# A change to a kernel

A Trainium2 kernel in raw Bass for eight cores. Each change is traced through the code before it is run; then its result is given, and at the end why.

## The inputs

From the reference program:

~~~python
kernel_name = 'mk_seq_postln_d1_jaxref_1024_a2efdd'
def setup_inputs(seed: int = 0):
    np.random.seed(seed)
    _w = jnp.asarray
    def _L0_attn_setup():
        import jax, jax.numpy as jnp
        import numpy as np
        B, T, D, H = (64, 512, 1024, 1024)
        key = jax.random.key(seed)
        k1, k2, k3 = jax.random.split(key, 3)
        scale = 0.02
        return {'x': jax.random.normal(k1, (B, T, D), dtype=jnp.float32), 'Wi': jax.random.normal(k2, (H, D), dtype=jnp.float32) * scale, 'bi': jnp.zeros((H,), dtype=jnp.float32), 'Wh': jax.random.normal(k3, (H, H), dtype=jnp.float32) * scale, 'bh': jnp.zeros((H,), dtype=jnp.float32)}
    _L0_attn_in = _L0_attn_setup()
    def _L0_ffn_setup():
        import jax, jax.numpy as jnp
        import numpy as np
        TOP_K = 4
        N_GROUP = 4
        TOPK_GROUP = 2
        ROUTED_SCALING = 1.0
        def _route(x_flat, gate_weight, e_bias):
            T = x_flat.shape[0]
            E = gate_weight.shape[0]
            logits = jnp.einsum('th,eh->te', x_flat, gate_weight)
            scores = jax.nn.sigmoid(logits)
            scores_for_choice = scores + e_bias[None, :]
            grp = scores_for_choice.reshape(T, N_GROUP, E // N_GROUP)
            top2, _ = jax.lax.top_k(grp, 2)
            group_scores = top2.sum(axis=-1)
            _, group_idx = jax.lax.top_k(group_scores, TOPK_GROUP)
            group_mask = jax.nn.one_hot(group_idx, N_GROUP, dtype=scores.dtype).sum(axis=1)
            score_mask = jnp.repeat(group_mask, E // N_GROUP, axis=1)
            tmp_scores = jnp.where(score_mask > 0, scores_for_choice, 0.0)
            _, topk_idx = jax.lax.top_k(tmp_scores, TOP_K)
            topk_weight = jnp.take_along_axis(scores, topk_idx, axis=1)
            denom = topk_weight.sum(axis=-1, keepdims=True) + 1e-20
            topk_weight = topk_weight / denom * ROUTED_SCALING
            return (topk_idx, topk_weight)
        key = jax.random.key(seed)
        k1, k2, k3, k4, k5 = jax.random.split(key, 5)
        B, S, H, I, E = (1, 2048, 1024, 512, 16)
        hidden_states = jax.random.normal(k1, (B, S, H), dtype=jnp.float32)
        gate_weight = jax.random.normal(k2, (E, H), dtype=jnp.float32) * (1.0 / np.sqrt(H))
        e_bias = jnp.zeros((E,), dtype=jnp.float32)
        gate_proj = jax.random.normal(k3, (E, I, H), dtype=jnp.float32) * 0.02
        up_proj = jax.random.normal(k4, (E, I, H), dtype=jnp.float32) * 0.02
        down_proj = jax.random.normal(k5, (E, H, I), dtype=jnp.float32) * 0.02
        return {'hidden_states': hidden_states, 'gate_weight': gate_weight, 'e_bias': e_bias, 'gate_proj': gate_proj, 'up_proj': up_proj, 'down_proj': down_proj}
    _L0_ffn_in = _L0_ffn_setup()
    _d = {
        "L0_attn_x": _L0_attn_in["x"],
        "L0_attn_Wi": _L0_attn_in["Wi"],
        "L0_attn_bi": _L0_attn_in["bi"],
        "L0_attn_Wh": _L0_attn_in["Wh"],
        "L0_attn_bh": _L0_attn_in["bh"],
        "L0_ffn_gate_weight": _L0_ffn_in["gate_weight"],
        "L0_ffn_e_bias": _L0_ffn_in["e_bias"],
        "L0_ffn_gate_proj": _L0_ffn_in["gate_proj"],
        "L0_ffn_up_proj": _L0_ffn_in["up_proj"],
        "L0_ffn_down_proj": _L0_ffn_in["down_proj"],
    }
    _x0 = _d["L0_attn_x"]
    _d["L0_attn_x"] = jax.random.normal(jax.random.fold_in(jax.random.key(seed), 1), (8, 2048, 1024), dtype=_x0.dtype)
    del _x0
    return _d
~~~

## The kernel

This version passes the check below. Parts that the changes do not touch are left out, as marked.

~~~python
import numpy as np
from contextlib import ExitStack
import concourse.bass as bass
import concourse.mybir as mybir
from concourse.bass_utils import run_bass_kernel_spmd
F32 = mybir.dt.float32
F16 = mybir.dt.float16
I32 = mybir.dt.int32
AF = mybir.ActivationFunctionType
OP = mybir.AluOpType
AX = mybir.AxisListType
D = 1024
T = 2048
NE = 16
II = 512
KC = D // 128
BIG = 65536.0
NT = 256
NTILE = T // NT
NSUB = T // 128
HR = 512
NP = 24
NS = 3
PSZ = 8192
FEAT = np.arange(D).reshape(4, 8, 32).transpose(1, 0, 2).reshape(D)
class Lane:
    def __init__(self, gen):
        self.gen = gen
        self.due = next(gen, None)
    def go(self, now):
        if self.due is None or self.due > now:
            return False
        self.due = next(self.gen, None)
        return True
def build_nc():
    nc = bass.Bass("TRN2", target_bir_lowering=False)
    x_fm = nc.dram_tensor("x_fm", [D, T], F32, kind="ExternalInput")
    wiT = nc.dram_tensor("wiT", [D, D], F32, kind="ExternalInput")
    whT = nc.dram_tensor("whT", [D, D], F32, kind="ExternalInput")
    b_in = nc.dram_tensor("b_in", [2, D], F32, kind="ExternalInput")
    gwT = nc.dram_tensor("gwT", [D, NE], F32, kind="ExternalInput")
    ebias = nc.dram_tensor("ebias", [1, NE], F32, kind="ExternalInput")
    moe_w = nc.dram_tensor("moe_w", [NP, 128, PSZ], F32, kind="ExternalInput")
    ident = nc.dram_tensor("ident", [128, 128], F16, kind="ExternalInput")
    invD_in = nc.dram_tensor("invD_in", [128, 128], F16, kind="ExternalInput")
    cidx_in = nc.dram_tensor("cidx_in", [128, 36], F32, kind="ExternalInput")
    w16 = nc.dram_tensor("w16", [NP, 128, PSZ], F16, kind="Internal")
    outT = nc.dram_tensor("outT", [D, T], F32, kind="ExternalOutput")
    es = ExitStack()
    with es:
        def sb(name, shape, dt):
            return es.enter_context(nc.sbuf_tensor(name, shape, dt))
        def psum(name):
            return es.enter_context(nc.psum_tensor(name, [128, 512], F32))
        def sem(name):
            return es.enter_context(nc.semaphore(name))
        id_sb = sb("id_sb", [128, 128], F16)
        invD_sb = sb("invD_sb", [128, 128], F16)
        cidx = sb("cidx", [128, 36], F32)
        eb_bc = sb("eb_bc", [128, NE], F32)
        gwT16 = sb("gwT16", [128, KC * NE], F16)
        bi_bc = sb("bi_bc", [128, 256], F32)
        warm = sb("warm", [128, 1], F32)
        wiT16 = sb("wiT16", [128, KC * D], F16)
        whT16 = sb("whT16", [128, KC * D], F16)
        x16 = [sb(f"x16_{i}", [128, KC * NT], F16) for i in range(2)]
        xi = [sb(f"xi{i}", [128, 256], F32) for i in range(2)]
        hist = sb("hist", [128, KC * HR], F16)
        h0 = sb("h0", [128, KC], F16)
        zt = [sb(f"zt{i}", [128, 128], F32) for i in range(2)]
        ru = [sb(f"ru{i}", [128, KC * NT], F32) for i in range(3)]
        u16 = [sb(f"u16_{i}", [128, KC * NT], F16) for i in range(2)]
        r16s = sb("r16s", [128, KC * 128], F16)
        r2s = sb("r2s", [128, KC * 128], F16)
        st_sb = sb("st_sb", [128, 256], F32)
        m2_sb = sb("m2_sb", [128, 128], F32)
        rs_sb = sb("rs_sb", [128, 128], F32)
        r16b = sb("r16b", [128, KC * NT], F16)
        r2b = sb("r2b", [128, KC * NT], F16)
        st2_sb = sb("st2_sb", [128, 512], F32)
        m22_sb = sb("m22_sb", [128, 256], F32)
# ... lines 82 to 84 left out
        R = [sb(f"rtR{i}", [128, 16], F32) for i in range(4)]
        G = [sb(f"rtG{i}", [128, 4], F32) for i in range(3)]
        H = [sb(f"rtH{i}", [128, 1], F32) for i in range(2)]
        comb16 = sb("comb16", [128, NE], F16)
        wbc = [sb(f"wbc{i}", [128, NE * NT], F16) for i in range(2)]
        s1 = [sb(f"s1_{i}", [128, NT], F32) for i in range(4)]
        s1w = [sb(f"s1w{i}", [128, NT], F32) for i in range(4)]
        act16 = sb("act16", [128, 64 * NT], F16)
        wsl = [sb(f"wsl{i}", [128, PSZ], F16) for i in range(NS)]
        zp = [psum(f"z{i}") for i in range(3)]
        xps = psum("xps")
        mps = psum("mps")
        pp = [psum(f"pp{i}") for i in range(3)]
        s_cst, s_wi, s_wh, s_gw, s_bias = sem("cst"), sem("wi"), sem("wh"), sem("gw"), sem("bias")
        s_x16 = [sem(f"x16l{i}") for i in range(2)]
        s_xl = [sem(f"xl{i}") for i in range(2)]
        s_cast = [sem(f"cast{i}") for i in range(NP)]
        s_wl = [sem(f"wl{i}") for i in range(NS)]
        s_h0, s_z, s_ta, s_tb, s_ha, s_hb = sem("h0r"), sem("z"), sem("ta"), sem("tb"), sem("ha"), sem("hb")
        s_xp, s_xi, s_xs, s_z0 = sem("xp"), sem("xi"), sem("xs"), sem("z0")
        s_m, s_mev = sem("m"), sem("mev")
        s_pr, s_r2 = sem("pr"), sem("r2")
        s_vc, s_rs, s_sub, s_un, s_u16, s_cb = sem("vc"), sem("rs"), sem("sub"), sem("un"), sem("u16r"), sem("cb")
        s_gu, s_sl, s_sw, s_act, s_dn, s_y = sem("gu"), sem("sl"), sem("sw"), sem("act"), sem("dn"), sem("y")
        s_p2, s_rs2, s_sub2, s_o, s_out = sem("p2"), sem("rs2"), sem("sub2"), sem("o"), sem("out")
        def cols(t, cc, n, lo, w, width):
            return bass.AP(t, cc * width + lo, [[t.shape[1], 128], [width, n], [1, w]])
        def rep(t, n, lo, w):
            return bass.AP(t, lo, [[t.shape[1], 128], [0, n], [1, w]])
        def h_chunk(t, b):
            if t == 0:
                return bass.AP(h0, b, [[KC, 128], [0, 32]])
            return bass.AP(hist, b * HR + (t - 1) % HR, [[KC * HR, 128], [0, 32]])
        unit_at, dn_at, st_at, lg_at, wb_at, ln2_at = {}, {}, {}, {}, {}, {}
        m_of = {}
        span = {}
        with nc.Block() as blk:
            @blk.tensor
            def _(te):
                def xi_mm(n, kc):
                    j = n // 8
                    for g in range(4):
                        mi = te.matmul(out=xps[32 * g:32 * g + 32, 0:256],
                                       lhsT=x16[j % 2][:, kc * NT + 32 * (n % 8): kc * NT + 32 * (n % 8) + 32],
                                       rhs=wiT16[:, kc * D + 256 * g: kc * D + 256 * (g + 1)],
                                       start=(kc == 0), stop=(kc == KC - 1),
                                       tile_position=(0, 32 * g), skip_group_check=True)
                        if kc == 0 and g == 0 and n > 0:
                            mi._wait_ge(s_xi, n)
                    if kc == KC - 1:
                        mi.then_inc(s_xp, 1)
                now = 0
                def moe():
                    for k in range(NTILE):
                        for q in range(64):
                            e, ic = divmod(q, 4)
                            n = NP * k + e
                            for half in range(2):
                                for kc in range(KC):
                                    yield (NT * (k + 1) + L_TILE if q == 0 and half == 0 and kc == 0 else 0)
                                    if half == 0 and kc == 0:
                                        if q == 0:
                                            te.wait_ge(s_u16, 4 * (k + 1))
                                        if ic == 0:
                                            te.wait_ge(s_wl[n % NS], 16 * (n // NS + 1))
                                    mi = te.matmul(out=pp[q % 3][:, NT * half:NT * (half + 1)],
                                                   lhsT=wsl[n % NS][:, 4096 * half + II * kc + 128 * ic:
                                                                    4096 * half + II * kc + 128 * (ic + 1)],
                                                   rhs=u16[k % 2][:, NT * kc:NT * (kc + 1)],
                                                   start=(kc == 0), stop=(kc == KC - 1), skip_group_check=True)
                                    if half == 0 and kc == 0:
                                        if q >= 3:
                                            mi._wait_ge(s_act, 64 * k + q - 2)
                                        elif k > 0:
                                            mi._wait_ge(s_y, 8 * (k - 1) + 6 + q)
                            mi.then_inc(s_gu, 1)
                            unit_at[k, q] = now
                        for h in range(KC):
                            n = NP * k + 16 + h
                            for i in range(64):
                                yield 0
                                if i == 0:
                                    te.wait_ge(s_wl[n % NS], 16 * (n // NS + 1))
                                mi = te.matmul(out=pp[(h + 1) % 3][:, 0:NT], lhsT=wsl[n % NS][:, 128 * i:128 * (i + 1)],
                                               rhs=act16[:, NT * i:NT * (i + 1)],
                                               start=(i == 0), stop=(i == 63), skip_group_check=True)
                                if h == 0 and i == 0:
                                    mi._wait_ge(s_act, 64 * k + 62)
                                elif h == 0 and i >= 62:
                                    mi._wait_ge(s_act, 64 * k + i + 1)
                                elif h >= 3 and i == 0:
                                    mi._wait_ge(s_y, 8 * k + h - 2)
                            mi.then_inc(s_dn, 1)
                            dn_at[k, h] = now
                def small():
                    m = 0
                    for k in range(NTILE):
                        for half in range(2):
                            j = 2 * k + half
                            s0 = 128 * (j + 1)
                            for kc in range(KC):
                                for src, lo in ((r16s, 0), (r2s, 128)):
                                    yield s0 + L_ST
                                    if kc == 0 and lo == 0:
                                        te.wait_ge(s_r2, j + 1)
                                    mi = te.matmul(out=mps[:, lo:lo + 128], lhsT=invD_sb[:, :],
                                                   rhs=src[:, 128 * kc:128 * (kc + 1)],
                                                   start=(kc == 0 and lo == 0), stop=(kc == KC - 1),
                                                   skip_group_check=True)
                                    if kc == 0 and lo == 0 and m > 0:
                                        mi._wait_ge(s_mev, m)
                            mi.then_inc(s_m, 1)
                            m_of["st", j] = m
                            m += 1
                            st_at[j] = now
                            for kc in range(KC):
                                yield s0 + L_LG
                                if kc == 0:
                                    te.wait_ge(s_u16, 2 * (j + 1))
                                mi = te.matmul(out=mps[:, 0:NE],
                                               lhsT=u16[k % 2][:, NT * kc + 128 * half: NT * kc + 128 * (half + 1)],
                                               rhs=gwT16[:, NE * kc:NE * (kc + 1)],
                                               start=(kc == 0), stop=(kc == KC - 1), skip_group_check=True)
                                if kc == 0:
                                    mi._wait_ge(s_mev, m)
                            mi.then_inc(s_m, 1)
                            m_of["lg", j] = m
                            m += 1
                            lg_at[j] = now
                            for w in range(4):
                                for i in range(4):
                                    yield s0 + L_WB + 2 * w
                                    if w == 0 and i == 0:
                                        te.wait_ge(s_cb, j + 1)
                                    mi = te.matmul(out=mps[:, 128 * i:128 * (i + 1)],
                                                   lhsT=bass.AP(comb16, 4 * w + i, [[NE, 128], [0, 128]]),
                                                   rhs=id_sb[:, :], start=True, stop=True, skip_group_check=True)
                                    if i == 0:
                                        mi._wait_ge(s_mev, m)
                                mi.then_inc(s_m, 1)
                                m_of["wb", j, w] = m
                                m += 1
                                wb_at[j, w] = now
                        if k > 0:
                            yield from ln2(k - 1, m, NT * (k + 1) + L_TILE + L_LN2)
                            m += 1
                    yield from ln2(NTILE - 1, m, 10 ** 6)
                def ln2(k, m, due):
                    for kc in range(KC):
                        for src, lo in ((r16b, 0), (r2b, NT)):
                            yield due
                            assert (k, KC - 1) in dn_at
                            if kc == 0 and lo == 0:
                                te.wait_ge(s_mev, m)
                            mi = te.matmul(out=mps[:, lo:lo + NT], lhsT=invD_sb[:, :],
                                           rhs=src[:, NT * kc:NT * (kc + 1)],
                                           start=(kc == 0 and lo == 0), stop=(kc == KC - 1), skip_group_check=True)
                            if lo == 0:
                                mi._wait_ge(s_p2, 8 * k + kc + 1)
                    mi.then_inc(s_m, 1)
                    m_of["st2", k] = m
                    ln2_at[k] = now
                te.wait_ge(s_cst, 16 * 12)
                te.wait_ge(s_wi, 16)
                for kc in range(KC):
                    if kc == 0:
                        te.wait_ge(s_x16[0], 16)
                    xi_mm(0, kc)
                te.wait_ge(s_wh, 16)
                te.wait_ge(s_gw, 16)
                te.wait_ge(s_h0, 1)
                for i in range(3):
                    for g in range(4):
                        mi = te.matmul(out=zp[i][32 * g:32 * g + 32, 0:256], lhsT=h_chunk(0, 0),
                                       rhs=whT16[:, 0:256], start=True, stop=False,
                                       tile_position=(0, 32 * g), skip_group_check=True)
# ... lines 261 to 263 left out
                while now < T or main.due is not None or side.due is not None:
                    if now < T:
                        t = now
                        for b in range(KC):
                            for g in range(4):
                                mi = te.matmul(out=zp[t % 3][32 * g:32 * g + 32, 0:256],
# ... lines 270 to 272 left out
                                               skip_group_check=True)
                                if t == 0 and b == 0 and g == 0:
                                    mi._wait_ge(s_xs, 1)
                                if t > 0 and b == 0 and g == 0:
                                    mi._wait_ge(s_ha, t)
                                if t > 0 and b == 4 and g == 0:
                                    mi._wait_ge(s_hb, t)
                        mi.then_inc(s_z, 1)
                        n = t // 32 + 1
                        if n < T // 32 and 8 <= t % 32 < 16:
                            if n % 8 == 0 and t % 32 == 8:
                                te.wait_ge(s_x16[(n // 8) % 2], 16 * (n // 16 + 1))
                            xi_mm(n, t % 32 - 8)
                    room += FILL if now < T else FILL_END
                    while room > 0:
                        if side.go(now):
                            room -= 0.5
                        elif main.go(now):
                            room -= 1.0
                        else:
                            room = 0.0
                    if main.due is None and side.due == 10 ** 6:
                        while side.due is not None:
                            side.go(10 ** 6)
                    now += 1
                span["steps"] = now
            @blk.scalar
            def _(sc):
                def silu():
                    for k in range(NTILE):
                        for q in range(64):
                            yield unit_at[k, q] + 1
                            sc.activation(out=s1[q % 4][:, :], in_=pp[q % 3][:, 0:NT],
                                          func=AF.Silu)._wait_ge(s_gu, 64 * k + q + 1).then_inc(s_sl, 1)
                def evac():
                    for k in range(NTILE):
                        for half in range(2):
                            j = 2 * k + half
                            yield st_at[j] + 1
                            sc.activation(out=st_sb[:, :], in_=mps[:, 0:256], func=AF.Copy
                                          )._wait_ge(s_m, m_of["st", j] + 1).then_inc(s_mev, 1)
                            for p in range(2):
                                yield lg_at[j] - 4 + 2 * p
                                sc.activation(out=cols(u16[k % 2], 4 * p, 4, 128 * half, 128, NT),
                                              in_=cols(ru[k % 3], 4 * p, 4, 128 * half, 128, NT),
                                              func=AF.Copy)._wait_ge(s_un, 2 * j + p + 1).then_inc(s_u16, 1)
                            yield lg_at[j] + 1
                            sc.activation(out=th_sb[:, :], in_=mps[:, 0:NE], func=AF.Tanh, scale=0.5
                                          )._wait_ge(s_m, m_of["lg", j] + 1).then_inc(s_mev, 1)
                            for w in range(4):
                                yield wb_at[j, w] + 1
                                sc.activation(out=cols(wbc[k % 2], 4 * w, 4, 128 * half, 128, NT),
                                              in_=mps[:, :].rearrange("p (e t) -> p e t", e=4),
                                              func=AF.Copy)._wait_ge(s_m, m_of["wb", j, w] + 1).then_inc(s_mev, 1)
                        if k > 0:
                            yield from evac2(k - 1)
                    yield from evac2(NTILE - 1)
                def evac2(k):
                    yield ln2_at[k] + 1
                    sc.activation(out=st2_sb[:, :], in_=mps[:, :], func=AF.Copy
                                  )._wait_ge(s_m, m_of["st2", k] + 1).then_inc(s_mev, 1)
                sc.activation(out=warm[:, :], in_=warm[:, :], func=AF.Silu)._wait_ge(s_h0, 1)
                main, side = Lane(silu()), Lane(evac())
                now = 0
                while now < T or main.due is not None or side.due is not None:
                    if now < T:
                        t = now
                        sc.activation(out=bass.AP(hist, t % HR, [[KC * HR, 128], [HR, 4]]),
                                      in_=bass.AP(zt[0], 0, [[128, 128], [32, 4]]),
                                      func=AF.Tanh)._wait_ge(s_ta, t + 1).then_inc(s_ha, 1)
                        sc.activation(out=bass.AP(hist, 4 * HR + t % HR, [[KC * HR, 128], [HR, 4]]),
                                      in_=bass.AP(zt[1], 0, [[128, 128], [32, 4]]),
                                      func=AF.Tanh)._wait_ge(s_tb, t + 1).then_inc(s_hb, 1)
                        main.go(now) or side.go(now)
                    else:
                        main.go(now)
                        side.go(now)
                    now += 1
            @blk.vector
            def _(v):
                vc = 0
                def xi_out():
                    for n in range(1, T // 32):
                        yield 32 * (n - 1) + 17
                        v.tensor_tensor(out=xi[n % 2][:, :], in0=xps[:, 0:256], in1=bi_bc[:, :],
                                        op=OP.add)._wait_ge(s_xp, n + 1).then_inc(s_xi, 1)
                def moe():
                    for k in range(NTILE):
                        for q in range(64):
                            yield unit_at[k, q] + 2
                            v.tensor_tensor(out=act16[:, NT * q:NT * (q + 1)], in0=pp[q % 3][:, NT:2 * NT],
                                            in1=s1w[q % 4][:, :], op=OP.mult
                                            )._wait_ge(s_sw, 64 * k + q + 1).then_inc(s_act, 1)
                        for h in range(KC):
                            yield dn_at[k, h] + 1
                            v.tensor_tensor(out=ru[k % 3][:, NT * h:NT * (h + 1)], in0=pp[(h + 1) % 3][:, 0:NT],
                                            in1=ru[k % 3][:, NT * h:NT * (h + 1)], op=OP.add
                                            )._wait_ge(s_dn, 8 * k + h + 1).then_inc(s_y, 1)
                def ln1():
                    for k in range(NTILE):
# ... lines 373 to 397 left out
                def tick():
                    nonlocal vc
                    vc += 1
                def rsqrt(var, y, w, s_last, per):
                    def done(i):
                        i._wait_ge(s_vc, vc).then_inc(s_vc, 1)
                        tick()
# ... lines 405 to 424 left out
                def route(j):
                    def done(i):
                        i._wait_ge(s_vc, vc).then_inc(s_vc, 1)
                        tick()
# ... lines 429 to 474 left out
                    ts(out=comb16[:, :], in0=R[2][:, :], scalar1=H[1][:, 0:1], scalar2=None,
                       op0=OP.mult)._wait_ge(s_vc, vc).then_inc(s_cb, 1)
                def ln2():
                    for k in range(NTILE):
                        yield ln2_at[k] + 2
                        v.tensor_tensor(out=m22_sb[:, :], in0=st2_sb[:, 0:NT], in1=st2_sb[:, 0:NT], op=OP.mult
                                        )._wait_ge(s_mev, m_of["st2", k] + 1).then_inc(s_vc, 1)
                        tick()
                        v.scalar_tensor_tensor(out=m22_sb[:, :], in0=st2_sb[:, NT:2 * NT], scalar=1e-5, in1=m22_sb[:, :],
                                               op0=OP.add, op1=OP.subtract
                                        )._wait_ge(s_vc, vc).then_inc(s_vc, 1)
                        tick()
                        yield from rsqrt(m22_sb, rs2_sb, st2_sb[:, NT:2 * NT], s_rs2, 2)
                        for p in range(4):
                            yield 0
                            a = cols(ru[k % 3], 2 * p, 2, 0, NT, NT)
                            v.tensor_tensor(out=a, in0=a, in1=rep(st2_sb, 2, 0, NT),
                                            op=OP.subtract).then_inc(s_sub2, 1)
                        for p in range(4):
                            yield 0
                            a = cols(ru[k % 3], 2 * p, 2, 0, NT, NT)
                            if p == 0:
                                v.wait_ge(s_rs2, k + 1)
                            v.tensor_tensor(out=a, in0=a, in1=rep(rs2_sb, 2, 0, NT),
                                            op=OP.mult)._wait_ge(s_sub2, 4 * k + p + 1).then_inc(s_o, 1)
                v.memset(warm[:], 0.0)
                v.memset(h0[:], 0.0).then_inc(s_h0, 1)
                v.wait_ge(s_cst, 16 * 12)
                v.tensor_tensor(out=bi_bc[:], in0=bi_bc[:, :], in1=rs2_sb[:, :], op=OP.add).then_inc(s_bias, 1)
                v.wait_ge(s_bias, 1)
                v.tensor_tensor(out=xi[0][:, :], in0=xps[:, 0:256], in1=bi_bc[:, :],
                                op=OP.add)._wait_ge(s_xp, 1).then_inc(s_xi, 1)
                def seed(t):
                    return v.stream_shuffle(out=zp[t % 3][:, 0:256], in_=xi[(t // 32) % 2][:, :], mask=[t % 32] * 32)
                v.wait_ge(s_z0, 1)
                seed(0)._wait_ge(s_xi, 1).then_inc(s_xs, 1)
                seed(1)
                xil, main, side, fin = Lane(xi_out()), Lane(moe()), Lane(ln1()), Lane(ln2())
                now = 0
                while now < T or main.due is not None or side.due is not None or fin.due is not None:
                    if now < T:
                        t = now
                        v.transpose(out=zt[0][:, :], in_=zp[t % 3][:, 0:128])._wait_ge(s_z, t + 1).then_inc(s_ta, 1)
                        v.transpose(out=zt[1][:, :], in_=zp[t % 3][:, 128:256]).then_inc(s_tb, 1)
                        if t + 2 < T:
                            seed(t + 2)
                        main.go(now) or xil.go(now) or side.go(now) or fin.go(now)
                    else:
                        main.go(now)
                        side.go(now)
                        fin.go(now)
                    now += 1
            @blk.gpsimd
            def _(gp):
                x_v = x_fm[:].rearrange("(c p) t -> p c t", p=128)
                def load_x16(j):
                    gp.dma_start(out=x16[j % 2][:].rearrange("p (c t) -> p c t", c=KC),
                                 in_=x_v[:, :, NT * j:NT * (j + 1)]).then_inc(s_x16[j % 2], 16)
                def load_x(j):
                    k, half = divmod(j, 2)
                    if k >= 3 and half == 0:
                        gp.wait_ge(s_out, 16 * (k - 2))
                    gp.dma_start(out=cols(ru[k % 3], 0, KC, 128 * half, 128, NT),
                                 in_=x_v[:, :, 128 * j:128 * (j + 1)]).then_inc(s_xl[j % 2], 16)
                def resid():
                    for j in range(NSUB):
                        k, half = divmod(j, 2)
                        a = cols(ru[k % 3], 0, KC, 128 * half, 128, NT)
                        yield 128 * (j + 1)
                        gp.wait_ge(s_xl[j % 2], 16 * (j // 2 + 1))
                        gp.wait_ge(s_ha, 128 * (j + 1))
                        gp.tensor_tensor(out=a, in0=a, in1=cols(hist, 0, KC, (128 * j) % HR, 128, HR),
                                         op=OP.add)._wait_ge(s_hb, 128 * (j + 1)).then_inc(s_pr, 1)
                        yield 0
                        gp.tensor_copy(out=r16s[:, :].rearrange("p (c t) -> p c t", c=KC), in_=a
                                       )._wait_ge(s_pr, j + 1)
                        yield 0
                        gp.tensor_tensor(out=r2s[:, :].rearrange("p (c t) -> p c t", c=KC), in0=a, in1=a,
                                         op=OP.mult).then_inc(s_r2, 1)
                        yield 0
                        if j + 1 < NSUB:
                            load_x(j + 1)
                        if half == 1 and k + 2 < NTILE:
                            gp.wait_ge(s_xp, 8 * k + 8)
                            load_x16(k + 2)
                def moe():
                    for k in range(NTILE):
                        for q in range(64):
                            e = q // 4
                            yield unit_at[k, q] + 1
                            gp.tensor_tensor(out=s1w[q % 4][:, :], in0=s1[q % 4][:, :],
                                             in1=wbc[k % 2][:, NT * e:NT * (e + 1)], op=OP.mult
                                             )._wait_ge(s_sl, 64 * k + q + 1).then_inc(s_sw, 1)
                        for h in range(KC):
                            yield dn_at[k, h] + 1
                            a = ru[k % 3][:, NT * h:NT * (h + 1)]
                            gp.tensor_copy(out=r16b[:, NT * h:NT * (h + 1)], in_=a)._wait_ge(s_y, 8 * k + h + 1)
                            gp.tensor_tensor(out=r2b[:, NT * h:NT * (h + 1)], in0=a, in1=a,
                                             op=OP.mult).then_inc(s_p2, 1)
                def casts():
                    for i in range(NP):
                        yield CAST_EVERY * i
                        if i > 0:
                            gp.wait_ge(s_ha, CAST_EVERY * i)
                        gp.dma_start(out=w16[i], in_=moe_w[i]).then_inc(s_cast[i], 16)
                load_x16(0)
                gp.dma_start(out=wiT16[:].rearrange("p (c n) -> p c n", c=KC),
                             in_=wiT[:].rearrange("(c p) n -> p c n", p=128)).then_inc(s_wi, 16)
                gp.dma_start(out=whT16[:].rearrange("p (c n) -> p c n", c=KC),
                             in_=whT[:].rearrange("(c p) n -> p c n", p=128)).then_inc(s_wh, 16)
                gp.dma_start(out=gwT16[:].rearrange("p (c n) -> p c n", c=KC),
                             in_=gwT[:].rearrange("(c p) n -> p c n", p=128)).then_inc(s_gw, 16)
                load_x(0)
                load_x16(1)
                main, side, fin = Lane(moe()), Lane(resid()), Lane(casts())
                now = 0
                while main.due is not None or side.due is not None or fin.due is not None:
                    main.go(now)
                    side.go(now)
                    fin.go(now)
                    now += 1
            @blk.sync
            def _(sync):
                out_v = outT[:].rearrange("(c p) t -> p c t", p=128)
                def store(k):
                    sync.wait_ge(s_o, 4 * (k + 1))
                    sync.dma_start(out=out_v[:, :, NT * k:NT * (k + 1)],
                                   in_=ru[k % 3][:].rearrange("p (c t) -> p c t", c=KC)).then_inc(s_out, 16)
                for dst, srcap in ((id_sb, ident), (invD_sb, invD_in), (cidx, cidx_in)):
                    sync.dma_start(out=dst[:], in_=srcap[:]).then_inc(s_cst, 16)
                sync.dma_start(out=eb_bc[:], in_=bass.AP(ebias, 0, [[0, 128], [1, NE]])).then_inc(s_cst, 16)
                for g in range(4):
                    for row, dst in ((0, bi_bc), (1, rs2_sb)):
                        sync.dma_start(out=dst[32 * g:32 * (g + 1), :],
                                       in_=bass.AP(b_in, row * D + 256 * g, [[0, 32], [1, 256]])
                                       ).then_inc(s_cst, 16)
                for n in range(NP * NTILE):
                    k, i = divmod(n, NP)
                    if k == 0:
                        sync.wait_ge(s_cast[i], 16)
                    if n >= NS:
                        k0, i0 = divmod(n - NS, NP)
                        if i0 < 16:
                            sync.wait_ge(s_gu, 64 * k0 + 4 * (i0 + 1))
                        else:
                            sync.wait_ge(s_dn, 8 * k0 + i0 - 15)
                    sync.dma_start(out=wsl[n % NS][:, :], in_=w16[i]).then_inc(s_wl[n % NS], 16)
                    if k > 0 and i == 12:
                        store(k - 1)
                store(NTILE - 1)
                sync.wait_ge(s_out, 16 * NTILE)
    return nc
L_ST = 8
L_LG = 36
L_WB = 62
L_TILE = 74
L_LN2 = 24
CAST_EVERY = 18
FILL = 6.25
FILL_END = 16.0
def _host_consts():
    p16 = np.arange(16)
    row = np.concatenate([p16 % 4 - BIG, np.arange(4) - BIG, p16 - BIG]).astype(np.float32)
    return dict(ident=np.eye(128, dtype=np.float16),
                invD_in=np.full((128, 128), 1.0 / D, np.float16),
                cidx_in=np.ascontiguousarray(np.tile(row, (128, 1))))
# ... lines 641 to 644 left out
    gp = np.asarray(L0_ffn_gate_proj, np.float32)[:, :, FEAT]
# ... lines 646 to 648 left out
    for half, w in ((0, gp), (1, up)):
# ... lines 650 to 676 left out
~~~

## The check

Each version is built for the chip and then run in the instruction-level simulator with its race detector on. The run must end, and the outputs must be finite and agree with the reference within bounds. A version can fail by a data race, a semaphore race, a deadlock, NaN or inf, wrong values, a read of memory that it has not written, or a refusal by the build. The simulator fills memory that was never written with NaN and refuses most reads of bytes that still belong to an earlier tile. The race detector takes semaphore waits and drains, with what follows from them, as order. Queue order serves between TensorE's matmuls and transposes, except in the row-tile case below; on another engine it does not order a compute instruction's write after an earlier compute instruction's read, whatever the distance. It also counts as data races, when nothing orders them, two engines on one PSUM bank and 32-partition quadrant, reads included; two matmuls from different row tiles of one tiling mode into one bank and quadrant; and two Pool instructions in which different Q7 cores both read or both write the same 16 partitions, the cores being counted from each operand's start partition. A wait on an engine's compute instruction covers its earlier compute instructions. Most reads of SBUF or PSUM bytes last written under another tensor's name are refused, padding included.

## Change 1, to the kernel above

~~~diff
--- before.py
+++ after.py
@@ -15,6 +15,7 @@
 II = 512
 KC = D // 128
 BIG = 65536.0
+NBLK = T // 32
 NT = 256
 NTILE = T // NT
 NSUB = T // 128
@@ -45,6 +46,7 @@
     invD_in = nc.dram_tensor("invD_in", [128, 128], F16, kind="ExternalInput")
     cidx_in = nc.dram_tensor("cidx_in", [128, 36], F32, kind="ExternalInput")
     w16 = nc.dram_tensor("w16", [NP, 128, PSZ], F16, kind="Internal")
+    xid = nc.dram_tensor("xid", [NBLK, 128, 256], F32, kind="Internal")
     outT = nc.dram_tensor("outT", [D, T], F32, kind="ExternalOutput")
     es = ExitStack()
     with es:
@@ -64,7 +66,8 @@
         wiT16 = sb("wiT16", [128, KC * D], F16)
         whT16 = sb("whT16", [128, KC * D], F16)
         x16 = [sb(f"x16_{i}", [128, KC * NT], F16) for i in range(2)]
-        xi = [sb(f"xi{i}", [128, 256], F32) for i in range(2)]
+        xi = [sb(f"xi{i}", [128, 256], F32) for i in range(3)]
+        xo = [sb(f"xo{i}", [128, 256], F32) for i in range(2)]
         hist = sb("hist", [128, KC * HR], F16)
         h0 = sb("h0", [128, KC], F16)
         zt = [sb(f"zt{i}", [128, 128], F32) for i in range(2)]
@@ -90,7 +93,7 @@
         s1 = [sb(f"s1_{i}", [128, NT], F32) for i in range(4)]
         s1w = [sb(f"s1w{i}", [128, NT], F32) for i in range(4)]
         act16 = sb("act16", [128, 64 * NT], F16)
-        wsl = [sb(f"wsl{i}", [128, PSZ], F16) for i in range(NS)]
+        wsl = [sb(f"wsl{i}", [128, PSZ], F16) for i in range(NS - 1)] + [wiT16]
         zp = [psum(f"z{i}") for i in range(3)]
         xps = psum("xps")
         mps = psum("mps")
@@ -102,6 +105,8 @@
         s_wl = [sem(f"wl{i}") for i in range(NS)]
         s_h0, s_z, s_ta, s_tb, s_ha, s_hb = sem("h0r"), sem("z"), sem("ta"), sem("tb"), sem("ha"), sem("hb")
         s_xp, s_xi, s_xs, s_z0 = sem("xp"), sem("xi"), sem("xs"), sem("z0")
+        s_xst = [sem(f"xst{i}") for i in range(2)]
+        s_xr = [sem(f"xr{i}") for i in range(3)]
         s_m, s_mev = sem("m"), sem("mev")
         s_pr, s_r2 = sem("pr"), sem("r2")
         s_vc, s_rs, s_sub, s_un, s_u16, s_cb = sem("vc"), sem("rs"), sem("sub"), sem("un"), sem("u16r"), sem("cb")
@@ -176,7 +181,9 @@
                                     mi._wait_ge(s_y, 8 * k + h - 2)
                             mi.then_inc(s_dn, 1)
                             dn_at[k, h] = now
+                m_step = -2
                 def small():
+                    nonlocal m_step
                     m = 0
                     for k in range(NTILE):
                         for half in range(2):
@@ -184,7 +191,7 @@
                             s0 = 128 * (j + 1)
                             for kc in range(KC):
                                 for src, lo in ((r16s, 0), (r2s, 128)):
-                                    yield s0 + L_ST
+                                    yield max(s0 + L_ST, m_step + 2)
                                     if kc == 0 and lo == 0:
                                         te.wait_ge(s_r2, j + 1)
                                     mi = te.matmul(out=mps[:, lo:lo + 128], lhsT=invD_sb[:, :],
@@ -196,9 +203,9 @@
                             mi.then_inc(s_m, 1)
                             m_of["st", j] = m
                             m += 1
-                            st_at[j] = now
+                            st_at[j] = m_step = now
                             for kc in range(KC):
-                                yield s0 + L_LG
+                                yield st_at[j] + L_LG
                                 if kc == 0:
                                     te.wait_ge(s_u16, 2 * (j + 1))
                                 mi = te.matmul(out=mps[:, 0:NE],
@@ -210,10 +217,10 @@
                             mi.then_inc(s_m, 1)
                             m_of["lg", j] = m
                             m += 1
-                            lg_at[j] = now
+                            lg_at[j] = m_step = now
                             for w in range(4):
                                 for i in range(4):
-                                    yield s0 + L_WB + 2 * w
+                                    yield max(lg_at[j] + L_WB, m_step + 2 if i == 0 else 0)
                                     if w == 0 and i == 0:
                                         te.wait_ge(s_cb, j + 1)
                                     mi = te.matmul(out=mps[:, 128 * i:128 * (i + 1)],
@@ -224,15 +231,18 @@
                                 mi.then_inc(s_m, 1)
                                 m_of["wb", j, w] = m
                                 m += 1
-                                wb_at[j, w] = now
+                                wb_at[j, w] = m_step = now
                         if k > 0:
-                            yield from ln2(k - 1, m, NT * (k + 1) + L_TILE + L_LN2)
+                            while (k - 1, KC - 1) not in dn_at:
+                                yield now + 2
+                            yield from ln2(k - 1, m, dn_at[k - 1, KC - 1] + L_LN2)
                             m += 1
                     yield from ln2(NTILE - 1, m, 10 ** 6)
                 def ln2(k, m, due):
+                    nonlocal m_step
                     for kc in range(KC):
                         for src, lo in ((r16b, 0), (r2b, NT)):
-                            yield due
+                            yield max(due, m_step + 2 if kc == 0 and lo == 0 else 0)
                             assert (k, KC - 1) in dn_at
                             if kc == 0 and lo == 0:
                                 te.wait_ge(s_mev, m)
@@ -243,7 +253,7 @@
                                 mi._wait_ge(s_p2, 8 * k + kc + 1)
                     mi.then_inc(s_m, 1)
                     m_of["st2", k] = m
-                    ln2_at[k] = now
+                    ln2_at[k] = m_step = now
                 te.wait_ge(s_cst, 16 * 12)
                 te.wait_ge(s_wi, 16)
                 for kc in range(KC):
@@ -278,11 +288,12 @@
                                 if t > 0 and b == 4 and g == 0:
                                     mi._wait_ge(s_hb, t)
                         mi.then_inc(s_z, 1)
-                        n = t // 32 + 1
-                        if n < T // 32 and 8 <= t % 32 < 16:
-                            if n % 8 == 0 and t % 32 == 8:
+                        n = t // XI_STEPS + 1
+                        if n < NBLK:
+                            if n % 8 == 0 and t % XI_STEPS == 0:
                                 te.wait_ge(s_x16[(n // 8) % 2], 16 * (n // 16 + 1))
-                            xi_mm(n, t % 32 - 8)
+                            for kc in range(KC * (t % XI_STEPS) // XI_STEPS, KC * (t % XI_STEPS + 1) // XI_STEPS):
+                                xi_mm(n, kc)
                     room += FILL if now < T else FILL_END
                     while room > 0:
                         if side.go(now):
@@ -291,7 +302,7 @@
                             room -= 1.0
                         else:
                             room = 0.0
-                    if main.due is None and side.due == 10 ** 6:
+                    if main.due is None and side.due is not None and side.due >= 10 ** 6:
                         while side.due is not None:
                             side.go(10 ** 6)
                     now += 1
@@ -352,9 +363,11 @@
             def _(v):
                 vc = 0
                 def xi_out():
-                    for n in range(1, T // 32):
-                        yield 32 * (n - 1) + 17
-                        v.tensor_tensor(out=xi[n % 2][:, :], in0=xps[:, 0:256], in1=bi_bc[:, :],
+                    for n in range(1, NBLK):
+                        yield XI_STEPS * n
+                        if n > 2:
+                            v.wait_ge(s_xst[n % 2], 16 * ((n - 1) // 2))
+                        v.tensor_tensor(out=xo[n % 2][:, :], in0=xps[:, 0:256], in1=bi_bc[:, :],
                                         op=OP.add)._wait_ge(s_xp, n + 1).then_inc(s_xi, 1)
                 def moe():
                     for k in range(NTILE):
@@ -505,7 +518,10 @@
                 v.tensor_tensor(out=xi[0][:, :], in0=xps[:, 0:256], in1=bi_bc[:, :],
                                 op=OP.add)._wait_ge(s_xp, 1).then_inc(s_xi, 1)
                 def seed(t):
-                    return v.stream_shuffle(out=zp[t % 3][:, 0:256], in_=xi[(t // 32) % 2][:, :], mask=[t % 32] * 32)
+                    n = t // 32
+                    if t % 32 == 0 and n > 0:
+                        v.wait_ge(s_xr[n % 3], 16 * ((n + 2) // 3 if n % 3 else n // 3))
+                    return v.stream_shuffle(out=zp[t % 3][:, 0:256], in_=xi[n % 3][:, :], mask=[t % 32] * 32)
                 v.wait_ge(s_z0, 1)
                 seed(0)._wait_ge(s_xi, 1).then_inc(s_xs, 1)
                 seed(1)
@@ -518,7 +534,7 @@
                         v.transpose(out=zt[1][:, :], in_=zp[t % 3][:, 128:256]).then_inc(s_tb, 1)
                         if t + 2 < T:
                             seed(t + 2)
-                        main.go(now) or xil.go(now) or side.go(now) or fin.go(now)
+                        xil.go(now) or main.go(now) or side.go(now) or fin.go(now)
                     else:
                         main.go(now)
                         side.go(now)
@@ -554,9 +570,6 @@
                         yield 0
                         if j + 1 < NSUB:
                             load_x(j + 1)
-                        if half == 1 and k + 2 < NTILE:
-                            gp.wait_ge(s_xp, 8 * k + 8)
-                            load_x16(k + 2)
                 def moe():
                     for k in range(NTILE):
                         for q in range(64):
@@ -573,10 +586,18 @@
                                              op=OP.mult).then_inc(s_p2, 1)
                 def casts():
                     for i in range(NP):
-                        yield CAST_EVERY * i
-                        if i > 0:
-                            gp.wait_ge(s_ha, CAST_EVERY * i)
+                        yield CAST_FROM + CAST_EVERY * i
+                        gp.wait_ge(s_ha, CAST_FROM + CAST_EVERY * i)
                         gp.dma_start(out=w16[i], in_=moe_w[i]).then_inc(s_cast[i], 16)
+                def xloads():
+                    yield CAST_FROM
+                    gp.wait_ge(s_ha, CAST_FROM)
+                    load_x16(1)
+                    load_x(0)
+                    for j in range(2, T // 256):
+                        yield XI_STEPS * 8 * (j - 1) + 2
+                        gp.wait_ge(s_xp, 8 * (j - 1))
+                        load_x16(j)
                 load_x16(0)
                 gp.dma_start(out=wiT16[:].rearrange("p (c n) -> p c n", c=KC),
                              in_=wiT[:].rearrange("(c p) n -> p c n", p=128)).then_inc(s_wi, 16)
@@ -584,11 +605,10 @@
                              in_=whT[:].rearrange("(c p) n -> p c n", p=128)).then_inc(s_wh, 16)
                 gp.dma_start(out=gwT16[:].rearrange("p (c n) -> p c n", c=KC),
                              in_=gwT[:].rearrange("(c p) n -> p c n", p=128)).then_inc(s_gw, 16)
-                load_x(0)
-                load_x16(1)
-                main, side, fin = Lane(moe()), Lane(resid()), Lane(casts())
+                main, side, fin, xl = Lane(moe()), Lane(resid()), Lane(casts()), Lane(xloads())
                 now = 0
-                while main.due is not None or side.due is not None or fin.due is not None:
+                while main.due is not None or side.due is not None:
+                    xl.go(now)
                     main.go(now)
                     side.go(now)
                     fin.go(now)
@@ -608,29 +628,57 @@
                         sync.dma_start(out=dst[32 * g:32 * (g + 1), :],
                                        in_=bass.AP(b_in, row * D + 256 * g, [[0, 32], [1, 256]])
                                        ).then_inc(s_cst, 16)
-                for n in range(NP * NTILE):
-                    k, i = divmod(n, NP)
-                    if k == 0:
-                        sync.wait_ge(s_cast[i], 16)
-                    if n >= NS:
-                        k0, i0 = divmod(n - NS, NP)
-                        if i0 < 16:
-                            sync.wait_ge(s_gu, 64 * k0 + 4 * (i0 + 1))
+                def weights():
+                    for n in range(NP * NTILE):
+                        k, i = divmod(n, NP)
+                        if n >= NS:
+                            k0, i0 = divmod(n - NS, NP)
+                            yield unit_at[k0, 4 * i0 + 3] if i0 < 16 else dn_at[k0, i0 - 16]
+                            if i0 < 16:
+                                sync.wait_ge(s_gu, 64 * k0 + 4 * (i0 + 1))
+                            else:
+                                sync.wait_ge(s_dn, 8 * k0 + i0 - 15)
                         else:
-                            sync.wait_ge(s_dn, 8 * k0 + i0 - 15)
-                    sync.dma_start(out=wsl[n % NS][:, :], in_=w16[i]).then_inc(s_wl[n % NS], 16)
-                    if k > 0 and i == 12:
-                        store(k - 1)
+                            yield CAST_FROM + CAST_EVERY * i + 16
+                        if n == NS - 1:
+                            yield XI_STEPS * NBLK
+                            sync.wait_ge(s_xp, NBLK)
+                        if k == 0:
+                            sync.wait_ge(s_cast[i], 16)
+                        sync.dma_start(out=wsl[n % NS][:, :], in_=w16[i]).then_inc(s_wl[n % NS], 16)
+                        if k > 0 and i == 12:
+                            store(k - 1)
+                def xi_store():
+                    for n in range(1, NBLK):
+                        yield XI_STEPS * n + 1
+                        sync.wait_ge(s_xi, n + 1)
+                        sync.dma_start(out=xid[n], in_=xo[n % 2][:, :]).then_inc(s_xst[n % 2], 16)
+                def xi_load():
+                    for n in range(1, NBLK):
+                        yield max(32 * (n - 2), XI_STEPS * n + 3)
+                        if n > 2:
+                            sync.wait_ge(s_ha, 32 * (n - 2))
+                        sync.wait_ge(s_xst[n % 2], 16 * ((n + 1) // 2))
+                        sync.dma_start(out=xi[n % 3][:, :], in_=xid[n]).then_inc(s_xr[n % 3], 16)
+                wts, xst, xld = Lane(weights()), Lane(xi_store()), Lane(xi_load())
+                now = 0
+                while wts.due is not None:
+                    xst.go(now)
+                    xld.go(now)
+                    wts.go(now)
+                    now += 1
                 store(NTILE - 1)
                 sync.wait_ge(s_out, 16 * NTILE)
     return nc
 L_ST = 8
-L_LG = 36
-L_WB = 62
-L_TILE = 74
-L_LN2 = 24
-CAST_EVERY = 18
-FILL = 6.25
+L_LG = 27
+L_WB = 27
+L_TILE = 70
+L_LN2 = 14
+XI_STEPS = 4
+CAST_FROM = 4
+CAST_EVERY = 13
+FILL = 6.0
 FILL_END = 16.0
 def _host_consts():
     p16 = np.arange(16)
~~~

### Trace

1. Hunks in order.
- `NBLK = T // 32` = 64. `xid` is a new DRAM scratch [64,128,256].
- `xi` goes from 2 to 3 buffers; `xo` adds 2. `wsl[2]` becomes `wiT16`. New semaphores are `s_xst` (2) and `s_xr` (3).
- TensorE `small`/`ln2`: due steps are relative to `st_at`, `lg_at`, `m_step`, and `dn_at`.
- `xi_mm`: one block per `XI_STEPS` = 4 steps (was 32). The final-drain test changes.
- VectorE: `xi_out` writes `xo`, `seed` waits `s_xr`, lane order changes.
- Pool: `load_x16` moves out of `resid` into `xloads`; casts start at `CAST_FROM`.
- Sync: lanes `weights`, `xi_store`, `xi_load`. Constants change (`FILL` 6.0).

2. Space and operands. One `wsl` buffer (16 KiB per partition) goes; one `xi` and two `xo` (3 KiB) come. `wiT16` is [128, 8*1024] F16, and `PSZ` = 8192, so shape and dtype agree. No new operand puts Pool or a DMA on PSUM. `xid` and `w16` are sliced the same way.

3. `wiT16` as slot 2. Does load n=2 overwrite weights still in use? Its reader is `xi_mm`, with `n = t // 4 + 1` up to 63 (t=248..251). `s_xp` gets 1 from block 0 and 63 more: 64. The sync lane does `sync.wait_ge(s_xp, NBLK)` before that DMA, and that count comes from the last reader. The earlier Pool load into it is ordered by `s_wi` through TensorE. Reads by unit q=8 wait `s_wl[2]` >= 16. The first read under this name is therefore after its write, in the same tensor.

4. `xi_mm` cadence. `range(8*(t%4)//4, 8*(t%4+1)//4)` gives kc 0-1, 2-3, 4-5, 6-7. At t=4, `xi_mm(2,0)` waits `s_xi` >= 2, which is `xi_out` 1 at VectorE step 4. That step's transpose needs `s_z` >= 5, incremented by the step-4 matmul ahead of `xi_mm` in the queue. `xi_out` 1 itself waits `s_xp` >= 2, from t=3. The loop closes without a cycle, and `xps` is never written while VectorE reads it: the later matmuls sit behind the waiting one.

5. `xo` and `s_xst`. `xi_out` n waits `16*((n-1)//2)`: n=3 gives 16 (store 1), n=4 gives 16 (store 2), n=5 gives 32 (stores 1, 3), n=63 gives 496 (31 stores on slot 1). Store n follows `s_xi` >= n+1, so two stores on one semaphore are never in flight together. The Trainium skill's DMA page warns that shared in-flight increments make a partial count unreliable; here each slot has its own semaphore and the stores on it are chained. `xi_load` waits `16*((n+1)//2)`: n=1: 16, n=2: 16, n=3: 32. Right for the DRAM read after write.

6. `xi` and `s_xr`. Load n overwrites block n-3's slot; the last reader is `seed(32(n-2)-1)`. Load n waits `s_ha` >= 32(n-2), whose tanh waited `s_ta` from the transpose at step 32(n-2)-1, which is after that seed in VectorE's queue. A wait on a compute instruction covers the engine's earlier compute instructions, so n=3 (slot 0, `s_ha` >= 32) is safe. Seed counts: n=1, 2, 3 give 16; n=4 gives 32; n=5 gives 32; n=6 gives 32; n=63 gives 336 = 21 loads. Matches.

7. Could the in-order sync queue lock the recurrence? At step 32 it waits `s_ha` >= 32. Reaching that needs `xi_out` 7 at step 28, hence store 5, issued at 21. Load n is issued by step max(32(n-2), 4n+3), needed at step 32n-2: n=1 is 7 against 30. `weights` waits on `s_cast[0]` at 20, and that cast needs only `s_ha` >= 4. n=2 waits at step 256 for `s_xp` 64, met around t=251. Progress may stall in time but no wait depends on a later sync entry.

8. `xloads`. Block n=8 (t=28) needs `x16[1]` >= 16, issued at Pool step 4. j=2 waits `s_xp` >= 8 (blocks 0-7 finished with `x16[0]`), due 34, needed at n=16, t=60, count 32. j=7 is due 194, waits 48, needed at n=56, t=220, count 64. `resid` j=0 at 128 waits `s_ha` 128, before the need at t=220. The removed wait in `resid` belonged with the removed load. The lane ends by 303 at the latest for casts, long before `main`, so dropping `fin` from the loop test loses nothing.

9. `FILL` 6.0 against the work. A tile has 1536 main matmuls plus 96 side at 0.5: 1584, or 264 steps, against 256. The lag grows 8 steps per tile. `dn_at[k-1,7]` is about 326+264k, so `ln2(k-1)` is at about 340+264k, while the next `st` is due at 256k+392. For k=6 these are 1924 and 1928; `ln2` takes two steps, so `st` is not delayed. The `while` loop and the assert are satisfied.

10. Does the lag let a buffer be overwritten early? `u16` for k+2 is written near 256k+671; tile k's units end near 502+264k, and silu already waited on their `s_gu`. `wbc` for k+2 comes near 256k+703, after tile k's down matmuls, which waited `s_act`. `r16b` of tile k is written after `s_y`, behind TensorE's tile-k down matmuls, which are queued after `ln2(k-1)`. All ordered.

11. `wbc` has no direct wait on Pool. With 12 side matmuls per step, `st` ends at s0+9, `lg` is at s0+36, `wb` at s0+63, 65, 67, 69. The last copy is queued on ScalarE at s0+70. Tile k starts no earlier than s0+70, its first unit ends near s0+72, so silu is queued after. Pool's `s_sl` wait covers the earlier copies.

12. Are the VectorE chains still in time? `st` to `lg` remains s0+9 to s0+36; `lg` to `wb` becomes 27 steps, formerly 26. Main density falls slightly. Block output takes one step in four during j=0, when no MoE unit competes. The instruction counts of `ln1`, `route` and `rsqrt` are left out, so this closes only by the window not shrinking.

13. `store(k-1)` on sync at `unit_at[k,39]`, about 430+264k; `ln2` on VectorE starts near 344+264k as lowest lane. At k=6 it shares slots with `ln1` and `route` of j=14. TensorE can run on to unit 52 (about 35 steps) before the blocked weight load matters, leaving room for roughly 20 instructions. `s_vc` is counted in emission order, so interleaving stays consistent.

14. End. `ln2(7)` is due at 10**6 and drained when main is done; tile 7 starts at 2118, after the j=15 `wb` at about 2116. The sync lanes for `xi` finish by step 1952, before the last weights.

15. Weighing. No fault appears on the printed lines. The riskiest new access is the DMA into `wiT16` as a weight slot, closed by `sync.wait_ge(s_xp, NBLK)`. The remaining risk is a lane-order deadlock through the left-out chains. The forecast is a pass.

Verdict before the run: it passes the check (chance of passing: 80 in 100).

### Result

The version passed the check. It also gave the right result on a Trainium2 chip.

## Why change 1 passed

A near version deadlocked:

~~~text
DeadlockException: Deadlock detected!
simulate(): machine quiescent with 76 timeline(s) still parked — deadlock:
  core 0 I-74098: parked on SemWait { wait: SyncWait { sync_type: semaphore, id: 152, ant_name: Some("mev"), wait_mode: sem_ge_imm, wait_value: Some(90), wait_reg: None }, receive_overhead_ns: 29 }
  core 0 I-74115: pa
~~~

From that version to this one (the hunks that bear on the fault; 4 others are left out):

~~~diff
--- before.py
+++ after.py
@@ -182,5 +182,7 @@
                             mi.then_inc(s_dn, 1)
                             dn_at[k, h] = now
+                m_step = -2
                 def small():
+                    nonlocal m_step
                     m = 0
                     for k in range(NTILE):
@@ -190,5 +192,5 @@
                             for kc in range(KC):
                                 for src, lo in ((r16s, 0), (r2s, 128)):
-                                    yield s0 + L_ST
+                                    yield max(s0 + L_ST, m_step + 2)
                                     if kc == 0 and lo == 0:
                                         te.wait_ge(s_r2, j + 1)
@@ -238,7 +240,8 @@
                     yield from ln2(NTILE - 1, m, 10 ** 6)
                 def ln2(k, m, due):
+                    nonlocal m_step
                     for kc in range(KC):
                         for src, lo in ((r16b, 0), (r2b, NT)):
-                            yield due
+                            yield max(due, m_step + 2 if kc == 0 and lo == 0 else 0)
                             assert (k, KC - 1) in dn_at
                             if kc == 0 and lo == 0:
@@ -251,5 +254,5 @@
                     mi.then_inc(s_m, 1)
                     m_of["st2", k] = m
-                    ln2_at[k] = now
+                    ln2_at[k] = m_step = now
                 te.wait_ge(s_cst, 16 * 12)
                 te.wait_ge(s_wi, 16)
~~~

The weak point is the single `mps` bank. After the first group, every group's first matmul stalls TensorE's in-order queue until `s_mev` shows the previous group evacuated.

ScalarE queues `evac2` for `ln2` at `ln2_at[k] + 1`, behind that step's tanh. That tanh needs the same step's recurrence matmuls on TensorE. If the next group is emitted before those matmuls, the wait can never be met. The code decides this; `yield max(s0 + L_ST, m_step + 2)` keeps two steps between groups, so the matmuls precede the wait.

The near version parks on `mev` >= 90. Groups count 12 for tile 0 and 13 per later tile, so index 89 is `ln2(5)` and index 90 is `st` of j=14. The parked instruction is likely that `st` matmul; VectorE's `ln2(5)` also waits for 90, and the message names the instruction only as I-74098, which does not show which of the two it is.

By estimate, at `FILL` 6.0 a tile takes about 264 steps. The `yield now + 2` polls each cost 0.5 room, about 8 steps by k=6. `ln2(5)` then falls near 1930, past `st`'s 1928, with nothing between them.

The original kernel fixed `ln2` at 256k+354 and `st` at 256k+392.

The trace in hindsight. The forecast was right, but the trace missed the line that saves the kernel. Step 9 came closest.

Step 9 is false at "1924 and 1928; `ln2` takes two steps, so `st` is not delayed". It left out the polls, which put `ln2(5)` near 1930, so `st` of j=14 is overdue; the near version's wait on 90 fits this. No step tested the `s_mev` wait against `m_step + 2`; step 14 mentions only the drain.

Step 15 ranked the `wiT16` DMA as riskiest; its guard does hold. Step 12 rested on left-out chains, and step 13's "roughly 20 instructions" was a guess. The pass settles both for the simulator's schedule.

To carry over. When fixed emission steps become relative to lagging work, check each shared-bank wait for a queue cycle: the previous evacuation must not sit behind work that the waiting engine issues later. Include polling yields when estimating the lag.
